# A change to a kernel

A Trainium2 kernel in raw Bass. Each change is traced through the code before it is run; then its result is given, and at the end why.

## The inputs

From the reference program:

~~~python
kernel_name = 'mk_dlrm_tower_d1_rec_r8_ef8a60'
~~~

The reference program's inputs, by name, type and shape:

~~~text
dense_ctx: float32 [2048, 16]
ids: int32 [2048, 32]
tbl_0: float32 [125000, 64]
tbl_1: float32 [12500, 64]
tbl_2: float32 [12500, 64]
tbl_3: float32 [1250, 64]
tbl_4: float32 [1250, 64]
tbl_5: float32 [125000, 64]
tbl_6: float32 [12500, 64]
tbl_7: float32 [12500, 64]
tbl_8: float32 [1000, 64]
tbl_9: float32 [125000, 64]
tbl_10: float32 [12500, 64]
tbl_11: float32 [12500, 64]
tbl_12: float32 [1000, 64]
tbl_13: float32 [1000, 64]
tbl_14: float32 [1250, 64]
tbl_15: float32 [12500, 64]
tbl_16: float32 [1000, 64]
tbl_17: float32 [12500, 64]
tbl_18: float32 [1250, 64]
tbl_19: float32 [1000, 64]
tbl_20: float32 [1000, 64]
tbl_21: float32 [1250, 64]
tbl_22: float32 [1000, 64]
tbl_23: float32 [1250, 64]
tbl_24: float32 [1000, 64]
tbl_25: float32 [1250, 64]
tbl_26: float32 [1000, 64]
tbl_27: float32 [1000, 64]
tbl_28: float32 [1000, 64]
tbl_29: float32 [1250, 64]
tbl_30: float32 [1250, 64]
tbl_31: float32 [1000, 64]
W_top1: float32 [512, 512]
b_top1: float32 [512]
W_top2: float32 [512, 256]
b_top2: float32 [256]
W_top3: float32 [256, 1]
L0_rec_kernel: float32 [64, 496, 64]
~~~

## The kernel

This version passes the check below. Lines that stand in the diff are not repeated here, as marked.

~~~python
from contextlib import ExitStack
import concourse.bass as bass
from concourse import mybir
F32 = mybir.dt.float32
F32R = mybir.dt.float32r
I32 = mybir.dt.int32
ALU = mybir.AluOpType
ACT = mybir.ActivationFunctionType
B, F, E = 2048, 32, 64
DENSE, H1, H2 = 16, 512, 256
P = 128
# ... lines 12 to 78 stand in the diff
        for r in range(P):
            column_tile, s, half = r // 32, r % 32 // 2, r % 2
            quad = kb * Z_QUADS + s
            if quad < QUADS:
                group = DUO[2 * quad + column_tile // 2][column_tile % 2]
                rows.append(field_pairs(group)[half])
            else:
                rows.append(dense)
                dense += 1
    return rows
def dlrm_tower(nc, ids, tables, pair_kernel, dense, w1, b1, w2, b2, w3, z_dram, out):
    with ExitStack() as ctx:
        def psum(name, shape):
            return ctx.enter_context(nc.psum_tensor(name, shape, F32))
        def sem(name):
            return ctx.enter_context(nc.semaphore(name))
        place = [-(-nc.sbuf_base // 32) * 32]
        def sb(name, shape, dt, at=place):
            width = 4
            for s in shape[1:]:
                width *= s
            t = nc.alloc_sbuf_tensor_at(name, shape, dt, offset=at[0])
# ... lines 101 to 114 stand in the diff
        idx = sb("idx", [P, TILES, F], I32)
        identity = sb("identity", [P, P], F32)
        selector = sb("selector", [P, 62], F32)
        w1_sb = sb("w1_sb", [P, 4, H1], F32, freed)
        w2_sb = sb("w2_sb", [P, 4, H2], F32, freed)
        w3_sb = sb("w3_sb", [P, 2], F32, freed)
        b1_sb = sb("b1_sb", [P, 4], F32, freed)
        b2_sb = sb("b2_sb", [P, 2], F32, freed)
        z_sb = sb("z_sb", [P, CHUNKS, Z_BANKS, N], F32, freed)
# ... lines 124 to 149 stand in the diff
        bank_copied = sem("bank_copied")
        bank_spilled = sem("bank_spilled")
        dense_placed = sem("dense_placed")
        weights_landed = sem("weights_landed")
        z_landed = [sem(f"z_landed{c}") for c in range(CHUNKS)]
        h1_ready = sem("h1_ready")
        h1_kept = sem("h1_kept")
        h2_ready = sem("h2_ready")
        h2_kept = sem("h2_kept")
        y_ready = sem("y_ready")
        y_kept = sem("y_kept")
        out_written = sem("out_written")
        SPILLED = (Z_BANKS - 1 + 4) * 16
        def loaded(p, lo, hi):
            stage = stage_of(p)[0]
            if stage < STAGES:
                return staged[stage][lo:hi, :]
# ... lines 167 to 175 stand in the diff
            nc.gpsimd.memset(identity[:], 0.0).then_inc(identity_cleared, 1)
            pool.wait_ge(identity_cleared, 1)
            nc.gpsimd.affine_select(out=identity[:], in_=identity[:], compare_op=ALU.not_equal, fill=1.0, base=0,
# ... lines 179 to 199 stand in the diff
        @block.sync
        def _(sp):
            for p in range(PIECES):
                stage, uses = stage_of(p)
                if uses > 1:
                    sp.wait_ge(kernel_split, p + 1 - (STAGES if p < EARLY else LATE_STAGES))
                for half in range(2):
                    sp.dma_start(loaded(p, half * E, half * E + E), pair_kernel[p]).then_inc(kernel_landed[stage], 16)
            for q in range(4):
                sp.dma_start(z_dram[Z_BANKS - 1, q * 32 + SUM_ROWS:q * 32 + 32, :],
                             dense[q * 4:q * 4 + 4, :]).then_inc(dense_placed, 16)
            def spill(c, kb):
                sp.wait_ge(bank_copied, c * Z_BANKS + kb + 1)
                if kb < Z_BANKS - 1:
                    sp.dma_start(z_dram[kb, :, bass.ds(c * N, N)], sums[:]).then_inc(bank_spilled, 16)
                else:
                    for q in range(4):
                        sp.dma_start(z_dram[kb, q * 32:q * 32 + SUM_ROWS, bass.ds(c * N, N)],
                                     sums[q * 32:q * 32 + SUM_ROWS, :]).then_inc(bank_spilled, 16)
            for kb in range(Z_BANKS - 1):
                spill(0, kb)
            with sp.Fori(1, CHUNKS) as c:
                spill(c - 1, Z_BANKS - 1)
                for kb in range(Z_BANKS - 1):
                    spill(c, kb)
            sp.wait_ge(duo_ready, (CHUNKS - 1) * DUOS + freed_duo)
            for dst, src in ((w1_sb, w1), (w2_sb, w2), (w3_sb, w3), (b1_sb, b1), (b2_sb, b2)):
                sp.dma_start(dst[:], src).then_inc(weights_landed, 16)
            sp.wait_ge(dense_placed, 4 * 16)
            for c in range(CHUNKS):
                if c == CHUNKS - 1:
                    spill(c, Z_BANKS - 1)
                sp.wait_ge(bank_spilled, (c + 1) * SPILLED)
                sp.dma_start(z_sb[:, c], z_dram[:, :, c * N:c * N + N].rearrange("k p n -> p k n")).then_inc(z_landed[c], 16)
            sp.wait_ge(y_kept, CHUNKS)
            sp.dma_start(out, y_sb[:]).then_inc(out_written, 16)
# ... lines 236 to 271 stand in the diff
                kb, s = quad // Z_QUADS, quad % Z_QUADS
                if s == 0 and not (first and kb < 2):
                    pe.wait_ge(bank_copied, c * Z_BANKS + kb - 1)
                for q in range(4):
                    last = nc.tensor.matmul(sum_ps[kb % 2][32 * q:32 * q + 32, :], selector[:, 30 - 2 * s:62 - 2 * s],
                                            products[:, (2 * quad + q // 2) % 4, q % 2, :],
                                            start=(s == 0), stop=(s == Z_QUADS - 1 or quad == QUADS - 1))
                last.then_inc(quad_summed, 1)
            def chunk(c, first):
                if first:
# ... lines 282 to 311 stand in the diff
            add_up(CHUNKS - 1, QUADS - 1, False)
            def layer1(c):
                pe.wait_ge(z_landed[c], 16)
                for n in range(4):
                    if c:
                        pe.wait_ge(h1_kept, (c - 1) * 4 + n + 1)
                    else:
                        pe.wait_ge(duo_multiplied, CHUNKS * DUOS)
                    for kb in range(4):
                        last = nc.tensor.matmul(y_ps[n // 2][:, n % 2, :], w1_sb[:, kb, n * P:n * P + P],
                                                z_sb[:, c, kb, :], start=(kb == 0), stop=(kb == 3))
                    last.then_inc(h1_ready, 1)
            def layer2(c):
                pe.wait_ge(h1_kept, 4 * c + 4)
                for n in range(2):
                    if c:
                        pe.wait_ge(h2_kept, (c - 1) * 2 + n + 1)
                    else:
                        pe.wait_ge(bank_copied, CHUNKS * Z_BANKS)
                    for kb in range(4):
                        last = nc.tensor.matmul(sum_ps[n][:], w2_sb[:, kb, n * P:n * P + P], h1_sb[:, c % 2, kb, :],
                                                start=(kb == 0), stop=(kb == 3))
                    last.then_inc(h2_ready, 1)
            def layer3(c):
                pe.wait_ge(h2_kept, 2 * c + 2)
                if c >= 2:
                    pe.wait_ge(y_kept, c - 1)
                for kb in range(2):
                    last = nc.tensor.matmul(turned[c % 2][0:1, :], w3_sb[:, kb:kb + 1], h2_sb[:, c % 2, kb, :],
                                            start=(kb == 0), stop=(kb == 1))
                last.then_inc(y_ready, 1)
            pe.wait_ge(weights_landed, 5 * 16)
            for step in range(CHUNKS + 2):
                if step < CHUNKS:
                    layer1(step)
                if 1 <= step <= CHUNKS:
                    layer2(step - 1)
                if step >= 2:
# ... lines 350 to 420 stand in the diff
                chunk(c, False)
            copy_bank(CHUNKS - 1, Z_BANKS - 1, False)
            def keep1(c):
                if c >= 2:
                    act.wait_ge(h2_ready, 2 * (c - 1))
                for n in range(4):
                    act.wait_ge(h1_ready, 4 * c + n + 1)
                    nc.scalar.activation(h1_sb[:, c % 2, n, :], y_ps[n // 2][:, n % 2, :], ACT.Relu,
                                         bias=b1_sb[:, n:n + 1]).then_inc(h1_kept, 1)
            def keep2(c):
                if c >= 2:
                    act.wait_ge(y_ready, c - 1)
                for n in range(2):
                    act.wait_ge(h2_ready, 2 * c + n + 1)
                    nc.scalar.activation(h2_sb[:, c % 2, n, :], sum_ps[n][:], ACT.Relu,
                                         bias=b2_sb[:, n:n + 1]).then_inc(h2_kept, 1)
            act.wait_ge(weights_landed, 5 * 16)
            for step in range(CHUNKS + 1):
                if step < CHUNKS:
                    keep1(step)
                if step >= 1:
# ... lines 442 to 460 stand in the diff
                dve.wait_ge(duo_ready, c * DUOS + d + 1)
                s0, s1 = (slot_of(g) for g in DUO[d])
                if s0 == s1:
                    for bank in range(2):
                        last = nc.vector.tensor_tensor(products[:, d % 4, bank, :], y_ps[d % 2][:, bank, :],
                                                       multiplier[:, s0, :], ALU.mult)
                else:
                    last = nc.vector.tensor_tensor(products[:, d % 4], y_ps[d % 2][:],
                                                   multiplier[:, s0:s1 + 1:s1 - s0, :], ALU.mult)
# ... lines 470 to 481 stand in the diff
                    elif d in NEXT_SPLIT:
                        with dve.If(c < CHUNKS - 1):
                            split(c + 1, NEXT_SPLIT[d])
# ... lines 485 to 493 stand in the diff
                chunk(c, False)
            for c in range(CHUNKS):
                dve.wait_ge(y_ready, c + 1)
                nc.vector.tensor_copy(y_sb[:, c * N:c * N + N], turned[c % 2][0:1, :]).then_inc(y_kept, 1)
def kernel(**inputs):
    import numpy as np
    import concourse.bacc as bacc
    from concourse.bass_utils import run_bass_kernel_spmd
    pair_number = {}
    for i in range(F):
# ... lines 504 to 514 stand in the diff
    b1 = np.ascontiguousarray(np.asarray(inputs["b_top1"]).reshape(4, P).T)
    b2 = np.ascontiguousarray(np.asarray(inputs["b_top2"]).reshape(2, P).T)
    dense = np.ascontiguousarray(np.asarray(inputs["dense_ctx"]).T)
    arrays = {"ids": ids, "pair_kernel": pair_kernel, "dense": dense, "w1": w1, "b1": b1, "w2": w2, "b2": b2, "w3": w3}
    for f in range(F):
        arrays[f"tbl_{f}"] = np.ascontiguousarray(inputs[f"tbl_{f}"])
    nc = bacc.Bacc("TRN2", target_bir_lowering=False, num_devices=1)
    ap = {n: nc.dram_tensor(n + "_dram", a.shape, mybir.dt.from_np(a.dtype), kind="ExternalInput").ap()
          for n, a in arrays.items()}
    z_dram = nc.dram_tensor("z_dram", (Z_BANKS, P, B), F32, kind="Internal").ap()
    out = nc.dram_tensor("out_dram", (1, B), F32, kind="ExternalOutput").ap()
    dlrm_tower(nc, ap["ids"], [ap[f"tbl_{f}"] for f in range(F)], ap["pair_kernel"], ap["dense"], ap["w1"], ap["b1"],
               ap["w2"], ap["b2"], ap["w3"], z_dram, out)
    r = run_bass_kernel_spmd(nc, [{n + "_dram": a for n, a in arrays.items()}], core_ids=[0])
    return r.results[0]["out_dram"].reshape(B, 1)
~~~

## The check

Each version is built for the chip and then run in the instruction-level simulator with its race detector on. The run must end, and the outputs must be finite and agree with the reference within bounds. A version can fail by a data race, a semaphore race, a deadlock, NaN or inf, wrong values, a read of memory that it has not written, or a refusal by the build. The simulator fills memory that was never written with NaN and refuses most reads of bytes that still belong to an earlier tile. The race detector takes semaphore waits and drains, with what follows from them, as order. Queue order serves between TensorE's matmuls and transposes, except in the row-tile case below; on another engine it does not order a compute instruction's write after an earlier compute instruction's read, whatever the distance. It also counts as data races, when nothing orders them, two engines on one PSUM bank and 32-partition quadrant, reads included; two matmuls from different row tiles of one tiling mode into one bank and quadrant; and two Pool instructions in which different Q7 cores both read or both write the same 16 partitions, the cores being counted from each operand's start partition. A wait on an engine's compute instruction covers its earlier compute instructions. Most reads of SBUF or PSUM bytes last written under another tensor's name are refused, padding included.

## Change 1, to the kernel above

~~~diff
--- before.py
+++ after.py
@@ -12,67 +12,88 @@
 N = 512
 CHUNKS = B // N
 TILES = N // P
-LEFT = F // 4
-X_SLOTS = F // 2 - 1
-L_SLOT = X_SLOTS
+PAIRS = F // 2
+X_SLOTS = PAIRS - 1
+AC_SLOT, AD_SLOT = X_SLOTS, X_SLOTS + 1
+FOURS = F // 4
+SLOTS = X_SLOTS + 2
 def group_list():
-    groups = []
-    for j in range(2, F):
+    special = {m: [(4 * m + 1, AC_SLOT, m), (4 * m + 2, AD_SLOT, m)] for m in range(FOURS)}
+    groups = [(3, 0, None)] + special[0] + [(2, 2, None), (3, 2, None), (4, 0, None), (5, 0, None)]
+    for j in range(6, F):
         if j % 4 == 3:
-            groups.append(("left", j, j // 4))
-        groups += [("pair", j, k) for k in range(j // 2)]
-    return groups
+            groups += special[j // 4]
+        groups += [(j, k, None) for k in range(j // 2 if j % 4 != 2 else j // 2 - 1)]
+    soon = [(F - 1, k, None) for k in range(3)]
+    groups = [g for g in groups if g not in soon]
+    at = groups.index((F - 2, EARLY_LAST, None))
+    return groups[:at] + soon + groups[at:]
+EARLY_LAST = 7
 def slot_of(group):
-    kind, _, k = group
-    return k if kind == "pair" else L_SLOT
+    return group[1]
 def field_pairs(group):
-    kind, j, k = group
-    if kind == "pair":
-        return (2 * k, j), (2 * k + 1, j)
-    return (4 * k, 4 * k + 1), (4 * k + 2, 4 * k + 3)
-def moving_fields(group):
-    kind, j, k = group
-    return (j,) if kind == "pair" else (4 * k + 1, 4 * k + 3)
+    j, s, m = group
+    if m is None:
+        return (2 * s, j), (2 * s + 1, j)
+    return (4 * m, j), (4 * m + (2 if s == AC_SLOT else 3), j)
 GROUPS = group_list()
 DUOS = len(GROUPS) // 2
 QUADS = len(GROUPS) // 4
 DUO = [sorted(GROUPS[2 * d:2 * d + 2], key=slot_of) for d in range(DUOS)]
-REGULAR = [g for g in GROUPS if g[0] == "pair"]
 Z_QUADS = P // 8
 Z_BANKS = -(-QUADS // Z_QUADS)
 SUM_ROWS = 2 * (QUADS - (Z_BANKS - 1) * Z_QUADS)
-LEFT_COLS = LEFT * 3 * E
 PIECE = 1024
-PIECES = len(GROUPS) * 2 * E // PIECE
+PIECE_GROUPS = PIECE // (2 * E)
+PIECES = len(GROUPS) // PIECE_GROUPS
 STAGES, LATE_STAGES = 4, 2
 EARLY = PIECES - STAGES
 BORROWED_SLOT = X_SLOTS - LATE_STAGES * PIECE // N
-FIRST_BORROWED_FIELD = 2 * BORROWED_SLOT
-ROWS_RING = 8
+ROW_RING = 4
 HALF_RING = 4
+def half_slots():
+    slots = {}
+    for j in range(1, F):
+        if j % 4 >= 2 and j < F - 2:
+            slots[j] = j % 4 - 2
+        elif j < 20:
+            slots[j] = 3 - j % 4
+        else:
+            slots[j] = 2 + j % 2
+    return slots
+HALF_SLOT = half_slots()
+def predecessor(j):
+    here = [i for i in range(1, j) if HALF_SLOT[i] == HALF_SLOT[j]]
+    if here:
+        return here[-1], 0
+    return [i for i in range(1, F) if HALF_SLOT[i] == HALF_SLOT[j]][-1], 1
 def stage_of(p):
     if p < EARLY:
         return p % STAGES, p // STAGES + 1
     return STAGES + (p - EARLY) % LATE_STAGES, (p - EARLY) // LATE_STAGES + 1
-def kernel_piece(group):
-    return 0 if group[0] == "left" else 1 + REGULAR.index(group) * 2 * E // PIECE
 def duos_where(test):
     return [d for d in range(DUOS) if any(test(g) for g in DUO[d])]
-FIRST_DUO = {j: duos_where(lambda g: j in (g[1],))[0] for j in range(2, F)}
-LAST_MOVING = {j: duos_where(lambda g: j in moving_fields(g))[-1] for j in range(1, F)}
-LAST_READ = {s: duos_where(lambda g: g[0] == "pair" and slot_of(g) == s)[-1] for s in range(X_SLOTS)}
-LEFT_DUO = {m: duos_where(lambda g: g[0] == "left" and g[2] == m)[0] for m in range(LEFT)}
-PIECES_BY = {j: min(PIECES, -(-PIECES * (j + 1) // (FIRST_BORROWED_FIELD - 2))) for j in range(F)}
-NEXT_TURN = {FIRST_DUO[F - 2]: 0, FIRST_DUO[F - 1]: 1, FIRST_DUO[F - 1] + 4: 2, FIRST_DUO[F - 1] + 6: 3}
-NEXT_SPLIT = {FIRST_DUO[F - 1] // 2 * 2 + 6: 1}
-def split_before():
+FIRST_DUO = {q: duos_where(lambda g: g[0] // 2 == q and g[2] is None)[0] for q in range(1, PAIRS)}
+FIRST_DUO[0] = 0
+FIRST_OF = {j: duos_where(lambda g: g[0] == j and g[1] >= 3 or g[0] == j < F - 1)[0] for j in range(1, F)}
+LAST_MOVING = {j: duos_where(lambda g: g[0] == j)[-1] for j in range(1, F)}
+LAST_READ = {s: duos_where(lambda g: slot_of(g) == s)[-1] for s in range(X_SLOTS)}
+SPECIAL_DUO = {m: duos_where(lambda g: g[2] == m)[-1] for m in range(FOURS)}
+PIECES_BY = {q: min(PIECES, -(-PIECES * (q + 1) // (BORROWED_SLOT - 1))) for q in range(PAIRS)}
+def split_schedule():
     at = {}
-    for j in range(4, F):
-        early, late = FIRST_DUO[j - 2] + 2, FIRST_DUO[j]
-        at[j] = min(early - 1, late) if j < 10 else early + early % 2 if early + early % 2 <= late else min(early, late)
+    for q in range(2, PAIRS):
+        first, before = FIRST_DUO[q], FIRST_DUO[q - 1]
+        even = before + 2 + before % 2
+        at[2 * q] = even if even < first else first - 1
+        at[2 * q + 1] = min(at[2 * q] + 2, first)
     return at
-SPLIT_BEFORE = split_before()
-COPY_BEFORE = {kb: DUO[2 * (Z_QUADS * (kb + 1) + 1)][-1][1] + 3 for kb in range(Z_BANKS - 1)}
+SPLIT_BEFORE = split_schedule()
+TURN_BEFORE = {q: 0 if q < 4 else max(FIRST_DUO[q - 2], SPLIT_BEFORE[2 * q - 3]) for q in range(2, PAIRS)}
+TURN_BEFORE[3] = 1
+NEXT_SPLIT = {LAST_MOVING[F - 2] + 2: 1, LAST_MOVING[F - 2] + 5: 2, LAST_MOVING[F - 2] + 6: 3}
+NEXT_TURN = {max(FIRST_DUO[PAIRS - 2], SPLIT_BEFORE[F - 3]): 0, SPLIT_BEFORE[F - 1]: 1, LAST_MOVING[F - 2] + 3: 2}
+COPY_BEFORE = {kb: DUO[2 * (Z_QUADS * (kb + 1) + 1)][-1][0] // 2 + 2 for kb in range(Z_BANKS - 1)}
 def z_rows():
     rows, dense = [], 0
     for kb in range(Z_BANKS):
@@ -101,14 +122,12 @@
             at[0] += -(-width // 32) * 32
             return t
         kernel_at = place[0]
-        k_left = sb("k_left", [P, LEFT, 3, E], F32R)
         freed = [place[0]]
-        k_reg = sb("k_reg", [P, len(REGULAR), 2 * E], F32R)
-        staged = [nc.alloc_sbuf_tensor_at(f"staged{i}", [P, PIECE], F32,
-                                          offset=freed[0] + (EARLY - 1 + i) * 4 * PIECE) for i in range(STAGES)]
-        multiplier = sb("multiplier", [P, X_SLOTS + 1, N], F32)
-        rows = sb("rows", [P, ROWS_RING, TILES, E], F32)
-        doubled = sb("doubled", [P, TILES, 2, E], F32)
+        kernel_sb = sb("kernel_sb", [P, len(GROUPS), 2 * E], F32R)
+        staged = [nc.alloc_sbuf_tensor_at(f"staged{i}", [P, PIECE], F32, offset=kernel_at + (EARLY + i) * 4 * PIECE)
+                  for i in range(STAGES)]
+        multiplier = sb("multiplier", [P, SLOTS, N], F32)
+        rows = sb("rows", [P, ROW_RING, TILES, 2, E], F32)
         halves = sb("halves", [P, HALF_RING, 2, N], F32R)
         products = sb("products", [P, 4, 2, N], F32)
         sums = sb("sums", [P, N], F32)
@@ -124,26 +143,25 @@
         h1_sb = sb("h1_sb", [P, 2, 4, N], F32, freed)
         h2_sb = sb("h2_sb", [P, 2, 2, N], F32, freed)
         y_sb = sb("y_sb", [1, B], F32, freed)
-        freed_groups = -(-(freed[0] - kernel_at - 4 * LEFT_COLS) // (4 * 2 * E))
-        freed_duo = FIRST_DUO[REGULAR[freed_groups][1] + 1]
+        freed_duo = -(-(freed[0] - kernel_at) // (4 * 2 * E * 2))
         y_ps = [psum(f"y_ps{i}", [P, 2, N]) for i in range(2)]
         sum_ps = [psum(f"sum_ps{i}", [P, N]) for i in range(2)]
         turned = [psum(f"turned{i}", [P, N]) for i in range(2)]
         ids_landed = sem("ids_landed")
-        rows_landed = [sem(f"rows_landed{i}") for i in range(ROWS_RING)]
-        rows_doubled = sem("rows_doubled")
+        rows_landed = [sem(f"rows_landed{i}") for i in range(ROW_RING)]
         pool_passed = sem("pool_passed")
         identity_cleared = sem("identity_cleared")
         identity_made = sem("identity_made")
         selector_cleared = sem("selector_cleared")
         selector_made = sem("selector_made")
-        zeros_made = sem("zeros_made")
         kernel_landed = [sem(f"kernel_landed{i}") for i in range(STAGES + LATE_STAGES)]
         kernel_high = sem("kernel_high")
         kernel_split = sem("kernel_split")
-        field_turned = sem("field_turned")
-        field_stored = sem("field_stored")
+        pair_turned = sem("pair_turned")
+        pair_stored = sem("pair_stored")
+        special_stored = sem("special_stored")
         field_split = sem("field_split")
+        field_ready = sem("field_ready")
         duo_ready = sem("duo_ready")
         duo_multiplied = sem("duo_multiplied")
         quad_summed = sem("quad_summed")
@@ -167,9 +185,7 @@
             at = BORROWED_SLOT + (stage - STAGES) * PIECE // N
             return multiplier[lo:hi, at:at + PIECE // N, :].rearrange("p s n -> p (s n)")
         def kept(p, lo, hi):
-            if p == 0:
-                return k_left[lo:hi, :, 0:3:2, :]
-            return k_reg[lo:hi, (p - 1) * 8:p * 8, :].rearrange("p g (b e) -> p g b e", e=E)
+            return kernel_sb[lo:hi, p * PIECE_GROUPS:(p + 1) * PIECE_GROUPS, :].rearrange("p g e -> p (g e)")
         block = ctx.enter_context(nc.Block())
         @block.gpsimd
         def _(pool):
@@ -179,21 +195,23 @@
                                     pattern=[[-1, P]], channel_multiplier=1).then_inc(identity_made, 1)
             def gather(c, first):
                 if not first:
-                    for s in range(ROWS_RING):
-                        pool.wait_ge(rows_landed[s], c * (F // ROWS_RING) * TILES * 16)
+                    for s in range(ROW_RING):
+                        pool.wait_ge(rows_landed[s], c * (PAIRS // ROW_RING) * 2 * TILES * 16)
                         pool.sem_inc(pool_passed, 1)
                 src = ids[:, 0] if first else ids[:, bass.ds(c, 1)].rearrange("p o t f -> p (o t) f")
                 pool.dma_start(idx[:], src).then_inc(ids_landed, 16)
                 pool.wait_ge(ids_landed, c * 16 + 16)
                 pool.sem_inc(pool_passed, 1)
-                for j in range(F):
-                    if not first or j >= ROWS_RING:
-                        pool.wait_ge(rows_doubled, c * F + (j - ROWS_RING + 1))
+                for q in range(PAIRS):
+                    if not first or q >= ROW_RING:
+                        pool.wait_ge(pair_turned, c * PAIRS + (q - ROW_RING + 1))
                         pool.sem_inc(pool_passed, 1)
-                    for t in range(TILES):
-                        pool.indirect_dma_start(rows[:, j % ROWS_RING, t, :], None, tables[j],
-                                                bass.IndirectOffsetOnAxis(ap=idx[:, t, j:j + 1], axis=0)
-                                                ).then_inc(rows_landed[j % ROWS_RING], 16)
+                    for h in range(2):
+                        j = 2 * q + h
+                        for t in range(TILES):
+                            pool.indirect_dma_start(rows[:, q % ROW_RING, t, h, :], None, tables[j],
+                                                    bass.IndirectOffsetOnAxis(ap=idx[:, t, j:j + 1], axis=0)
+                                                    ).then_inc(rows_landed[q % ROW_RING], 16)
             gather(0, True)
             with pool.Fori(1, CHUNKS) as c:
                 gather(c, False)
@@ -236,36 +254,24 @@
             sp.wait_ge(out_written, 16)
         @block.tensor
         def _(pe):
-            def turn(c, j, first):
-                pe.wait_ge(rows_doubled, c * F + j + 1)
-                if j == 2:
-                    pe.wait_ge(field_stored, c * F + 1)
-                elif j > 2:
-                    pe.wait_ge(field_split, c * (F - 1) + j - 2)
+            def turn(c, q, first):
+                pe.wait_ge(rows_landed[q % ROW_RING], (c * (PAIRS // ROW_RING) + q // ROW_RING + 1) * 2 * TILES * 16)
+                if q >= 2:
+                    pe.wait_ge(field_split, c * (F - 1) + 2 * q - 3)
                 elif not first:
-                    pe.wait_ge(field_split, c * (F - 1) + j - 1)
+                    pe.wait_ge(field_split, (c - 1) * (F - 1) + F - 3 + 2 * q)
                 for t in range(TILES):
-                    last = nc.tensor.transpose(turned[j % 2][:, t * P:(t + 1) * P],
-                                               doubled[:, t].rearrange("p d e -> p (d e)"),
-                                               identity[:])
-                last.then_inc(field_turned, 1)
+                    last = nc.tensor.transpose(turned[q % 2][:, t * P:(t + 1) * P],
+                                               rows[:, q % ROW_RING, t].rearrange("p h e -> p (h e)"), identity[:])
+                last.then_inc(pair_turned, 1)
             def bilinear(c, d, first):
                 if not first or d >= 2:
                     pe.wait_ge(duo_multiplied, c * DUOS + d - 1)
                 for bank, group in enumerate(DUO[d]):
-                    kind, j, k = group
-                    if kind == "pair":
-                        r = REGULAR.index(group)
-                        parts = [(k_reg[:, r, :], j)]
-                    else:
-                        blocks = k_left[:, k].rearrange("p b e -> p (b e)")
-                        parts = [(blocks[:, 0:2 * E], 4 * k + 1), (blocks[:, E:3 * E], 4 * k + 3)]
-                    for n, (stationary, field) in enumerate(parts):
-                        for half in range(2):
-                            last = nc.tensor.matmul(y_ps[d % 2][:, bank, :], stationary,
-                                                    halves[:, field % HALF_RING, half, :],
-                                                    start=(n == 0 and half == 0),
-                                                    stop=(n == len(parts) - 1 and half == 1))
+                    for half in range(2):
+                        last = nc.tensor.matmul(y_ps[d % 2][:, bank, :], kernel_sb[:, GROUPS.index(group), :],
+                                                halves[:, HALF_SLOT[group[0]], half, :],
+                                                start=(half == 0), stop=(half == 1))
                 last.then_inc(duo_ready, 1)
             def add_up(c, quad, first):
                 pe.wait_ge(duo_multiplied, c * DUOS + 2 * quad + 2)
@@ -282,30 +288,27 @@
                     pe.wait_ge(identity_made, 1)
                     turn(c, 0, first)
                     turn(c, 1, first)
-                    turn(c, 2, first)
-                    turn(c, 3, first)
-                    pe.wait_ge(zeros_made, 1)
-                    pe.wait_ge(selector_made, 2)
-                else:
-                    add_up(c - 1, QUADS - 1, False)
-                pieces = 0
+                pieces, fields = 0, 0
                 for d in range(DUOS):
                     if d in NEXT_TURN and first:
                         turn(c + 1, NEXT_TURN[d], False)
                     elif d in NEXT_TURN:
                         with pe.If(c < CHUNKS - 1):
                             turn(c + 1, NEXT_TURN[d], False)
-                    for j in range(2, F):
-                        if FIRST_DUO[j] == d:
-                            if j + 2 < F:
-                                turn(c, j + 2, first)
-                            pe.wait_ge(field_split, c * (F - 1) + j)
-                    if first and max(map(kernel_piece, DUO[d])) + 1 > pieces:
-                        pieces = max(map(kernel_piece, DUO[d])) + 1
+                    for q in range(2 if first else 3, PAIRS):
+                        if TURN_BEFORE[q] == d:
+                            turn(c, q, first)
+                    if max(g[0] for g in DUO[d]) > fields:
+                        fields = max(g[0] for g in DUO[d])
+                        pe.wait_ge(field_ready, c * (F - 1) + fields)
+                    if first and d * 2 // PIECE_GROUPS + 1 > pieces:
+                        pieces = d * 2 // PIECE_GROUPS + 1
                         pe.wait_ge(kernel_split, pieces)
                     bilinear(c, d, first)
                     if d % 2 and d > 2:
                         add_up(c, d // 2 - 1, first)
+                    elif d == 0 and not first:
+                        add_up(c - 1, QUADS - 1, False)
             chunk(0, True)
             with pe.Fori(1, CHUNKS) as c:
                 chunk(c, False)
@@ -350,71 +353,80 @@
                     layer3(step - 2)
         @block.scalar
         def _(act):
-            def as_groups(ap):
-                return ap.rearrange("p (g b e) -> p g b e", b=2, e=E)
             def kernel_piece_high(p):
                 stage, uses = stage_of(p)
                 act.wait_ge(kernel_landed[stage], uses * 32)
                 if p >= EARLY:
                     act.wait_ge(kernel_split, EARLY)
-                nc.scalar.activation(kept(p, 0, P), as_groups(loaded(p, 0, P)), ACT.Copy).then_inc(kernel_high, 1)
-            def double(c, j):
-                act.wait_ge(rows_landed[j % ROWS_RING], (c * (F // ROWS_RING) + j // ROWS_RING + 1) * TILES * 16)
-                if not isinstance(c, int) or j:
-                    act.wait_ge(field_turned, c * F + j)
-                nc.scalar.activation(doubled[:], rows[:, j % ROWS_RING].unsqueeze(2).broadcast_to([P, TILES, 2, E]),
-                                     ACT.Copy).then_inc(rows_doubled, 1)
-            def store(c, j, first):
-                act.wait_ge(field_turned, c * F + j + 1)
-                bank = turned[j % 2]
-                ops = []
-                if j:
-                    if j > HALF_RING:
-                        act.wait_ge(duo_ready, c * DUOS + LAST_MOVING[j - HALF_RING] + 1)
-                    elif not first:
-                        before = j + F - HALF_RING if j < HALF_RING else F - HALF_RING
-                        act.wait_ge(duo_ready, (c - 1) * DUOS + LAST_MOVING[before] + 1)
-                    last = nc.scalar.activation(halves[:, j % HALF_RING, 0, :], bank[:], ACT.Copy)
-                if j < 2 * X_SLOTS:
+                nc.scalar.activation(kept(p, 0, P), loaded(p, 0, P), ACT.Copy).then_inc(kernel_high, 1)
+            def copy(dst, src):
+                return nc.scalar.activation(dst, src, ACT.Copy)
+            def half(h):
+                return slice(h * E, h * E + E)
+            def store(c, q, first):
+                act.wait_ge(pair_turned, c * PAIRS + q + 1)
+                bank = turned[q % 2]
+                for h in range(2):
+                    j = 2 * q + h
+                    if j:
+                        before, last_chunk = predecessor(j)
+                        if not last_chunk:
+                            act.wait_ge(duo_ready, c * DUOS + LAST_MOVING[before] + 1)
+                        elif not first:
+                            act.wait_ge(duo_ready, (c - 1) * DUOS + LAST_MOVING[before] + 1)
+                        last = copy(halves[half(h), HALF_SLOT[j], 0, :], bank[half(h), :])
+                if q < X_SLOTS:
                     if not first:
-                        act.wait_ge(duo_multiplied, (c - 1) * DUOS + LAST_READ[j // 2] + 1)
-                    elif j == FIRST_BORROWED_FIELD:
+                        act.wait_ge(duo_multiplied, (c - 1) * DUOS + LAST_READ[q] + 1)
+                    elif q == BORROWED_SLOT:
                         act.wait_ge(kernel_split, PIECES)
-                    at = j % 2 * E
-                    last = nc.scalar.activation(multiplier[at:at + E, j // 2, :], bank[at:at + E, :], ACT.Copy)
-                if j % 4 == 2:
-                    m = j // 4
-                    if m:
-                        act.wait_ge(duo_multiplied, c * DUOS + LEFT_DUO[m - 1] + 1)
-                    elif not first:
-                        act.wait_ge(duo_multiplied, (c - 1) * DUOS + LEFT_DUO[LEFT - 1] + 1)
-                    act.wait_ge(field_stored, c * F + j - 1)
-                    nc.scalar.activation(multiplier[0:E, L_SLOT, :], multiplier[0:E, j // 2 - 1, :], ACT.Copy)
-                    last = nc.scalar.activation(multiplier[E:P, L_SLOT, :], bank[E:P, :], ACT.Copy)
-                last.then_inc(field_stored, 1)
+                    last = copy(multiplier[:, q, :], bank[:])
+                else:
+                    special(c, q // 2, bank, first)
+                    last = act
+                if last is act:
+                    act.sem_inc(pair_stored, 1)
+                else:
+                    last.then_inc(pair_stored, 1)
+            def special(c, m, cd, first):
+                if m:
+                    act.wait_ge(duo_multiplied, c * DUOS + SPECIAL_DUO[m - 1] + 1)
+                elif not first:
+                    act.wait_ge(duo_multiplied, (c - 1) * DUOS + SPECIAL_DUO[FOURS - 1] + 1)
+                copy(multiplier[half(0), AC_SLOT:AD_SLOT + 1, :],
+                     multiplier[half(0), 2 * m, :].unsqueeze(1).broadcast_to([E, 2, N]))
+                copy(multiplier[half(1), AC_SLOT, :], cd[half(0), :])
+                copy(multiplier[half(1), AD_SLOT, :], cd[half(1), :]).then_inc(special_stored, 1)
+            def twin(c, q, first):
+                act.wait_ge(pair_stored, c * PAIRS + q + 1)
+                fields = [(h, 2 * q + h) for h in range(2) if 2 * q + h]
+                for h, j in fields:
+                    copy(halves[half(1 - h), HALF_SLOT[j], 0, :], halves[half(h), HALF_SLOT[j], 0, :].bitcast(F32))
+                if q % 2 and q < X_SLOTS:
+                    special(c, q // 2, multiplier[:, q, :], first)
+                for h, j in fields:
+                    act.wait_ge(field_split, c * (F - 1) + j)
+                    copy(halves[half(1 - h), HALF_SLOT[j], 1, :],
+                         halves[half(h), HALF_SLOT[j], 1, :].bitcast(F32)).then_inc(field_ready, 1)
             def copy_bank(c, kb, first):
                 act.wait_ge(quad_summed, c * QUADS + min(Z_QUADS * (kb + 1), QUADS))
                 if not first or kb:
                     act.wait_ge(bank_spilled, c * SPILLED + kb * 16)
                 nc.scalar.activation(sums[:], sum_ps[kb % 2][:], ACT.Copy).then_inc(bank_copied, 1)
             def chunk(c, first):
-                double(c, 0)
-                for j in range(F):
+                for q in range(PAIRS):
                     if first:
-                        for p in range(PIECES_BY[j - 1] if j else 0, PIECES_BY[j]):
+                        for p in range(PIECES_BY[q - 1] if q else 0, PIECES_BY[q]):
                             kernel_piece_high(p)
                     for kb in range(Z_BANKS - 1):
-                        if COPY_BEFORE[kb] == j:
+                        if COPY_BEFORE[kb] == q:
                             copy_bank(c, kb, first)
-                    if not first and j + 1 < F:
-                        double(c, j + 1)
-                    store(c, j, first)
-                    if first and j + 1 < F:
-                        double(c, j + 1)
-                    if j == 8 and not first:
+                    store(c, q, first)
+                    twin(c, q, first)
+                    if q == 2 and not first:
                         copy_bank(c - 1, Z_BANKS - 1, False)
                 for kb in range(Z_BANKS - 1):
-                    if COPY_BEFORE[kb] >= F:
+                    if COPY_BEFORE[kb] >= PAIRS:
                         copy_bank(c, kb, first)
             chunk(0, True)
             with act.Fori(1, CHUNKS) as c:
@@ -442,19 +454,19 @@
                     keep2(step - 1)
         @block.vector
         def _(dve):
-            nc.vector.memset(k_left[:, :, 1, :].bitcast(F32), 0.0).then_inc(zeros_made, 1)
             nc.vector.memset(selector[:], 0.0).then_inc(selector_cleared, 1)
             dve.wait_ge(selector_cleared, 1)
             nc.vector.memset(selector[0:E, 30:31], 1.0).then_inc(selector_made, 1)
             nc.vector.memset(selector[E:P, 31:32], 1.0).then_inc(selector_made, 1)
             def kernel_piece_low(p):
                 dve.wait_ge(kernel_high, p + 1)
-                nc.vector.tensor_tensor(kept(p, E, P), loaded(p, E, P).rearrange("p (g b e) -> p g b e", b=2, e=E),
-                                        kept(p, E, P).bitcast(F32), ALU.subtract).then_inc(kernel_split, 1)
+                nc.vector.tensor_tensor(kept(p, E, P), loaded(p, E, P), kept(p, E, P).bitcast(F32),
+                                        ALU.subtract).then_inc(kernel_split, 1)
             def split(c, j):
-                dve.wait_ge(field_stored, c * F + j + 1)
-                nc.vector.tensor_tensor(halves[:, j % HALF_RING, 1, :], turned[j % 2][:],
-                                        halves[:, j % HALF_RING, 0, :].bitcast(F32), ALU.subtract).then_inc(field_split, 1)
+                dve.wait_ge(pair_stored, c * PAIRS + j // 2 + 1)
+                at = slice(j % 2 * E, j % 2 * E + E)
+                nc.vector.tensor_tensor(halves[at, HALF_SLOT[j], 1, :], turned[j // 2 % 2][at, :],
+                                        halves[at, HALF_SLOT[j], 0, :].bitcast(F32), ALU.subtract).then_inc(field_split, 1)
             def multiply(c, d, first):
                 if not first or d >= 4:
                     dve.wait_ge(quad_summed, c * QUADS + d // 2 - 1)
@@ -470,12 +482,15 @@
                 last.then_inc(duo_multiplied, 1)
             def chunk(c, first):
                 def split_next(j):
-                    if first:
-                        for p in range(PIECES_BY[j - 1] if j > 1 else 0, PIECES_BY[j]):
+                    if first and (j % 2 == 0 or j == 1):
+                        q = j // 2
+                        for p in range(PIECES_BY[q - 1] if q else 0, PIECES_BY[q]):
                             kernel_piece_low(p)
                     split(c, j)
-                for j in range(1 if first else 2, 4):
-                    split_next(j)
+                if first:
+                    for j in range(1, 4):
+                        split_next(j)
+                pairs, fours = 0, 0
                 for d in range(DUOS):
                     if d in NEXT_SPLIT and first:
                         split(c + 1, NEXT_SPLIT[d])
@@ -485,9 +500,13 @@
                     for j in range(4, F):
                         if SPLIT_BEFORE[j] == d:
                             split_next(j)
-                    for j in range(2, F):
-                        if FIRST_DUO[j] == d:
-                            dve.wait_ge(field_stored, c * F + j)
+                    for _, s, m in DUO[d]:
+                        if m is None and s + 1 > pairs:
+                            pairs = s + 1
+                            dve.wait_ge(pair_stored, c * PAIRS + pairs)
+                        elif m is not None and m + 1 > fours:
+                            fours = m + 1
+                            dve.wait_ge(special_stored, c * FOURS + fours)
                     multiply(c, d, first)
             chunk(0, True)
             with dve.Fori(1, CHUNKS) as c:
@@ -504,11 +523,12 @@
         for j in range(i + 1, F):
             pair_number[i, j] = len(pair_number)
     ids = np.ascontiguousarray(np.asarray(inputs["ids"]).reshape(CHUNKS, TILES, P, F).transpose(2, 0, 1, 3))
-    order = [pair_number[p] for g in sorted(GROUPS, key=lambda g: g[0] != "left") for p in field_pairs(g)]
-    k = np.asarray(inputs["L0_rec_kernel"])[:, order, :].reshape(E, PIECES, PIECE)
+    by_pair = np.asarray(inputs["L0_rec_kernel"]).transpose(1, 0, 2)
+    k = np.stack([by_pair[pair_number[i, j]] if i < j else by_pair[pair_number[j, i]].T
+                  for g in GROUPS for i, j in field_pairs(g)], axis=1).reshape(E, PIECES, PIECE)
     pair_kernel = np.ascontiguousarray(k.transpose(1, 0, 2))
     pairs = len(pair_number)
-    w1_rows = [pair_number[r] if isinstance(r, tuple) else pairs + r for r in z_rows()]
+    w1_rows = [pair_number[min(r), max(r)] if isinstance(r, tuple) else pairs + r for r in z_rows()]
     w1 = np.ascontiguousarray(np.asarray(inputs["W_top1"])[w1_rows].reshape(4, P, H1).transpose(1, 0, 2))
     w2 = np.ascontiguousarray(np.asarray(inputs["W_top2"]).reshape(4, P, H2).transpose(1, 0, 2))
     w3 = np.ascontiguousarray(np.asarray(inputs["W_top3"]).reshape(2, P).T)
~~~

### Trace

1. The hunks in order.
- Constants: groups become (field, slot, m), with slots 15 and 16 for specials, `HALF_SLOT`/`predecessor` for the four `halves` slots, and new schedules.
- SBUF: `kernel_sb` replaces `k_left`/`k_reg`, `doubled` goes, `rows` holds pairs, `multiplier` has 17 slots.
- Semaphores: `rows_doubled`, `zeros_made`, `field_turned`, `field_stored` go; `pair_turned`, `pair_stored`, `special_stored`, `field_ready` come.
- Pool: gathers by pair.
- PE: `turn` by pair, one stationary per group, `field_ready` wait, last `add_up` moved to d == 0.
- ACT: `store`, `special`, `twin` replace `double` and the old store.
- DVE: split on 64 partitions, waits on `pair_stored` and `special_stored`.
- Host: kernel blocks transposed where i > j, `min/max` for w1 rows.

2. Group count. The first seven are fixed. For j = 6..31 the sum of j//2 is 234, less 7 for j % 4 == 2, plus 14 for specials, which makes 241. The total is 248 groups, 124 duos, 62 quads and 31 pieces of 8 groups. Fields 0..3 give pairs 03, 13, 01, 21, 02, 32, all six once. The host transposes the blocks for (2,1) and (3,2), so the values hold.

3. Space. Per partition: `kernel_sb` 126976, `multiplier` 34816, `rows` 8192, `halves` 16384, `products` 16384, `sums` 2048, `idx` 512, `identity` 512, `selector` 256. That sums to 206080 bytes against about 212992. It fits unless the base is large, and the base is not printed.

4. Removed blocks. `pe.wait_ge(zeros_made, 1)` goes with its memset. `pe.wait_ge(selector_made, 2)` also goes. Is the selector still ordered before the first `add_up`? All three selector memsets are earlier DVE instructions than the multiplies, and `add_up` waits on `duo_multiplied`, which covers them.

5. Start of chunk 0. PE turns pairs 0 and 1, then pair 2 at d = 0 after `field_split` >= 1. ACT stores and twins pair 0, then pair 1, whose `twin` waits for splits 2 and 3; DVE issues splits 1, 2, 3 before its duo loop. Duo 0 = (3, slot 0), (1, slot 15) needs `field_ready` 3, which `twin(1)` gives. Duo 1 needs multiplier slot 2, hence `pair_stored` 3; `store(2)` for field 5 waits on field 1's last duo, 0. Split 4 falls at d = 1, and splits 5 and 6 at d = 2. Field 7 takes slot 1 after field 3, last read in duo 2 (`duo_ready` 3), which PE reaches with `field_ready` 4. This part advances.

6. Kernel pieces. `PIECES_BY[q]` is ceil(31(q+1)/10), so 31 by q = 9. Piece 27 waits for `kernel_split` 27 on ACT. DVE performs pieces 25 and 26 before split 16, so the count is reached. Slots 11..14 are borrowed, and `store` at q == 11 waits for all 31. This closes.

7. A middle ring case, fields 8 and 9. `HALF_SLOT[8]` is 3 with predecessor 4, and `HALF_SLOT[9]` is 2 with predecessor 5. Field 5's last group is special (5, AC_SLOT, 1), placed just before j = 7's groups, ahead of every group of fields 8 and 9. The wait can be met.

8. The end of the ring. Group positions before the move: j = 28 has 14 groups at 189..202, j = 29 has 14 at 203..216, and j = 30 starts at 217. `soon` puts (31,0), (31,1), (31,2) before (30,7), at 224..226. Then (30,7)..(30,13) stand at 227..233. `special[7]` = (29, AC_SLOT, 7), (30, AD_SLOT, 7) stands at 234 and 235, and (31,3)..(31,14) at 236..247.

So `LAST_MOVING[28]` = 101 and `LAST_MOVING[29]` = 117. Field 30 is first moved in duo 108, and field 31 in duo 112.

9. Which halves slots do 30 and 31 take? The first branch demands `j < F - 2`, false for both, and `j < 20` is false, so `slots[j] = 2 + j % 2` gives 30 -> 2 and 31 -> 3. Field 28 has slot 2 and field 29 has slot 3. Hence `predecessor(31)` = (29, 0).

In `store(0, 15)` the h = 1 turn issues `act.wait_ge(duo_ready, c * DUOS + LAST_MOVING[before] + 1)`, that is `duo_ready` >= 118. It applies in chunk 0 too, because `last_chunk` is 0. The h = 0 turn waits for 102.

10. Can PE reach duo 117 first? Before duo 108 it must pass `pe.wait_ge(field_ready, c * (F - 1) + fields)` with fields = 30. That count comes only from `twin(0, 15)`, which ACT runs after `store(0, 15)`. Duo 112 needs 31 in the same way. ACT waits for duo 117 while PE waits at duo 108 for ACT: a closed cycle. Slot 3 would have to hold 31 for duo 112 and still hold 29 for duo 117.

11. It closes even earlier. `FIRST_DUO` for pairs 14 and 15 is 94 and 108, so `SPLIT_BEFORE[30]` = 96 and `SPLIT_BEFORE[31]` = 98. At d = 96 DVE waits in `split(30)` for `pair_stored` 16, given only at the end of `store(0, 15)`. PE at d = 98 meets `NEXT_TURN[98]` = 1 and waits for `field_split` 31. With DVE stopped before multiply 96, `duo_multiplied` stays at 96; bilinear 97 needs 96 and issues, then PE stops at 98. `duo_ready` halts at 98, below 102 and 118. Semaphores only rise through these instructions, so no schedule escapes.

12. Another fault in the same store. For q = 15 `last = act`, and `act.sem_inc(pair_stored, 1)` stands alone. The Trainium skill's PSUM page says that an increment by a sequencer instruction does not signal completion of earlier engine work. `split` and `twin` would read `halves` without order. Execution never gets to that increment in chunk 0, since the wait for 118 precedes it.

13. Accesses before that point. `twin` for q < 15 waits on `pair_stored` attached to the copy of `multiplier[:, q, :]`, covering earlier ACT work. `special_stored` sits on its last copy. DVE's low half is copied after `field_split`. Reuse of `turned[q % 2]` waits on `field_split` >= 2q - 3, which follows `pair_stored`. The `split` operands begin in one quadrant, 0 or 64. `rows` reuse waits on `pair_turned`. No earlier fault appears.

14. Weighing: the cycle among ACT, PE and DVE near duo 98 of chunk 0 is certain on every schedule, while the bare increment comes behind it. The forecast is that the run stops in a deadlock.

Verdict before the run: it deadlocks (chance of passing: 3 in 100).

### Result

The version deadlocked.

~~~text
DeadlockException: Deadlock detected!
simulate(): machine quiescent with 21 timeline(s) still parked — deadlock:
  core 0 I-1066: parked on SemWait { wait: SyncWait { sync_type: semaphore, id: 126, ant_name: Some("bank_copied"), wait_mode: sem_ge_imm, wait_value: Some(2), wait_reg: None }, receive_overhead_ns: 0 }
  core 0 I-1562: parked on SemWait { wait: SyncWait { sync_type: semaphore, id: 124, ant_name: Some("duo_multiplied"), wait_mode: sem_ge_imm, wait_value: Some(41), wait_reg: None }, receive_overhead_ns: 29 }
  core 0 I-4084: parked on SemWait { wait: SyncWait { sync_type: semaphore, id: 123, ant_name: Some("duo_ready"), wait_mode: sem_ge_imm, wait_value: Some(43), wait_reg: None }, receive_overhead_ns: 8 }
[cut]
~~~

## Trying a fix

The uncut lines are SP in `spill(0, 1)`, PE before `bilinear` 42 (`duo_multiplied` 41) and, by the arithmetic, ACT in `store(0, 10)` (`duo_ready` 43). Field 20 succeeds field 17, whose special group 84 makes `LAST_MOVING[17]` 42. But `at[2 * q]` puts split 20 at duo 40, so DVE, likely in the cut part, awaits `pair_stored` 11 with 40 duos multiplied. PE stops after duo 41. The new split line ignores the predecessors. Splits 24 (60 against duo 62) and 28 (84 against 87) repeat this. Delaying each split suits all three. Steps 9 to 11 hold behind it: field 29 needs a slot outliving 31's arrival. Slot 0, last moved at duo 87, serves. Step 12's bare increment must ride on a copy.

~~~diff
--- before.py
+++ after.py
@@ -57,4 +57,6 @@
         if j % 4 >= 2 and j < F - 2:
             slots[j] = j % 4 - 2
+        elif j == F - 3:
+            slots[j] = 0
         elif j < 20:
             slots[j] = 3 - j % 4
@@ -86,5 +88,6 @@
         first, before = FIRST_DUO[q], FIRST_DUO[q - 1]
         even = before + 2 + before % 2
-        at[2 * q] = even if even < first else first - 1
+        freed = max(LAST_MOVING[i] for i, late in (predecessor(2 * q), predecessor(2 * q + 1)) if not late)
+        at[2 * q] = max(even if even < first else first - 1, freed)
         at[2 * q + 1] = min(at[2 * q] + 2, first)
     return at
@@ -367,4 +370,6 @@
                 act.wait_ge(pair_turned, c * PAIRS + q + 1)
                 bank = turned[q % 2]
+                if q >= X_SLOTS:
+                    special(c, q // 2, bank, first)
                 for h in range(2):
                     j = 2 * q + h
@@ -382,11 +387,5 @@
                         act.wait_ge(kernel_split, PIECES)
                     last = copy(multiplier[:, q, :], bank[:])
-                else:
-                    special(c, q // 2, bank, first)
-                    last = act
-                if last is act:
-                    act.sem_inc(pair_stored, 1)
-                else:
-                    last.then_inc(pair_stored, 1)
+                last.then_inc(pair_stored, 1)
             def special(c, m, cd, first):
                 if m:
~~~

Splits 20, 24, 28 and 30 move to duos 42, 62, 87 and 101, all before their fields' first duos, so PE can finish each predecessor while DVE waits. Field 31 now follows field 25, and the next chunk's field 2 follows 29, free after duo 117 and before its split at 122. Counts and space stay. The last pair's increment now follows all its ACT work. Risk remains in later chunks and in races that the deadlock hid. Chance of passing: 72 in 100.

The patched version passed the check.

The pass bears out the cure, in the simulator only, since the patched version was not run on a chip. The delay, slot and increment hunks ran together. The printed waits also place DVE: PE had passed the wait of `bilinear` 41 for 40 multiplied duos and lacked the 41st, so DVE stood before multiply 40, where split 20 falls. The delay moves split 16 too, from duo 24 to 25, and gives up lead: split 30 moves from 96 to 101. "follows all its ACT work" is false: `twin(c, 15)` comes later; the increment follows the copies of `store`.

## Why change 1 failed

A pair's first split must not come due before PE can issue the last groups of both fields' predecessors unaided, because `pair_stored` comes once for the pair. Before the change, `early` counted `FIRST_DUO[j - 2] + 2`, where the left group that last moves field j - 4 already lay behind. The pair schedule counts from the first duo of field 2q - 2 for both fields of pair q. In the failing splits 20, 24 and 28 the special group that last moves a predecessor stands later, just before the groups of field 2q - 1: for split 20 it is field 17's, before field 19's. A chip would hang too (not run); the Trainium skill's page on debugging hangs lists an unsatisfiable set of waits as a cause.

The trace in hindsight. Right outcome, wrong place: the reported stop is at duos 40 to 42, through fields 17 and 20. Steps 8 to 11 decided the forecast with a cycle of the same kind at fields 28 to 31. Its numbers (101, 117, 96, 98, 108) recount correctly, but it lies behind the first stop and was not run.

Step 13 is false in "No earlier fault appears", step 14 in "near duo 98", and step 11 in "`duo_ready` halts at 98": it halts at 42. Step 7 tested only fields 8 and 9, whose waits can be met.

The patched version has neither the late cycle, since field 31 now follows field 25 and split 30 falls at 101, nor step 12's bare `sem_inc`. The runs settle nothing about that increment. No step's finding rested on left-out lines.

To carry over. When a change reorders work around a small ring of buffers, tabulate for every entry the last use of its predecessor against the point where the consumer engine blocks for it, here, for both fields of a pair, last duo <= duo of the pair's first split + 1, instead of sampling one middle trip and the end.
